# A change to a kernel

A Trainium2 kernel in Tile for eight cores. Each change is traced through the code before it is run; then its result is given, and at the end why.

## The inputs

From the reference program:

~~~python
kernel_name = 'mk_xattn_ffn_d1_seqx_r2_95a615'
~~~

The reference program's inputs, by name, type and shape, before any split over the cores:

~~~text
x: bfloat16 [1, 4096, 512]
ctx_1024: bfloat16 [1, 3202, 512]
L0_xattn_Wq: bfloat16 [512, 512]
L0_xattn_bq: bfloat16 [512]
L0_xattn_Wk: bfloat16 [512, 512]
L0_xattn_bk: bfloat16 [512]
L0_xattn_Wv: bfloat16 [512, 512]
L0_xattn_bv: bfloat16 [512]
L0_xattn_Wo: bfloat16 [512, 512]
L0_xattn_bo: bfloat16 [512]
L0_ffn_W_enc: bfloat16 [512, 1024]
L0_ffn_b_enc: bfloat16 [1024]
L0_ffn_W_s2c: bfloat16 [1024, 64]
L0_ffn_b_s2c: bfloat16 [64]
L0_ffn_Wr: bfloat16 [64, 8]
L0_ffn_br: bfloat16 [8]
L0_ffn_W1: bfloat16 [8, 64, 512]
L0_ffn_b1: bfloat16 [8, 512]
L0_ffn_W2: bfloat16 [8, 512, 64]
L0_ffn_b2: bfloat16 [8, 64]
L0_ffn_W_c2s: bfloat16 [64, 1024]
L0_ffn_b_c2s: bfloat16 [1024]
L0_ffn_W_dec: bfloat16 [1024, 512]
L0_ffn_b_dec: bfloat16 [512]
L0_ffn_ln_g: bfloat16 [512]
L0_ffn_ln_b: bfloat16 [512]
~~~

## The kernel

This version passes the check below.

~~~python
from concourse import mybir, bass
from concourse.masks import make_identity
BF = mybir.dt.bfloat16
F32 = mybir.dt.float32
ALU = mybir.AluOpType
ACTF = mybir.ActivationFunctionType
AX = mybir.AxisListType
SCALE = 32.0 ** -0.5
EPS = 1e-5
SH0, SH1, SH2 = 25.0, 38.0, 52.0
def input_shard_spec():
    return {}
def kernel(tc, ins, outs):
    nc = tc.nc
    out = outs[0]
    x, ctx = ins["x"], ins["ctx_1024"]
    W = {k.split("_", 2)[2]: ins[k] for k in ins if k.startswith("L0_")}
    with (
        tc.sbuf_pool(name="cst", bufs=1) as cst,
        tc.sbuf_pool(name="wk", bufs=2) as wk,
        tc.sbuf_pool(name="wf", bufs=2) as wf,
        tc.sbuf_pool(name="big", bufs=3) as big,
        tc.sbuf_pool(name="pp", bufs=4) as pp,
        tc.psum_pool(name="pS", bufs=3) as pS,
        tc.psum_pool(name="pX", bufs=1) as pX,
        tc.psum_pool(name="pO", bufs=1) as pO,
    ):
        build(tc, nc, out, x, ctx, W, cst, wk, wf, big, pp, pS, pX, pO)
def build(tc, nc, out, x, ctx, W, cst, wk, wf, big, pp, pS, pX, pO):
    V, A, G, T = nc.vector, nc.scalar, nc.gpsimd, nc.tensor
    MT = mybir.EngineType
    def mk(name, shape, dt=BF):
        return cst.tile(shape, dt, name=name)
    ident = mk("ident", [128, 128])
    wn = {}
    WT = {n: mk(f"{n}T", [128, 4, 512]) for n in ("Wk", "Wq", "Wv", "Wo")}
    def load_w(n, eng):
        wn[n] = big.tile([128, 4, 512], BF, name=f"{n}n", tag="big")
        eng.dma_start(out=wn[n][:], in_=W[n].rearrange("(m p) i -> p m i", p=128))
    man = tc.manual_schedule(engines={MT.PE, MT.Activation, MT.DVE, MT.Pool, MT.SP})
    man.__enter__()
    load_w("Wk", nc.scalar)
    pid = nc.sync.partition_id()
    xt = [mk(f"xt{t}", [128, 512]) for t in range(4)]
    ct = [mk(f"ct{t}", [128, 512]) for t in range(4)]
    def load_x(t):
        for b2 in range(2):
            nc.sync.dma_start(out=xt[t][64 * b2:64 * b2 + 64, :], in_=x[0, bass.ds(1024 * t + 512 * b2 + 64 * pid, 64), :])
    def load_c(t):
        if t < 3:
            nc.sync.dma_start(out=ct[t][:], in_=ctx[0, bass.ds(1024 * t + 128 * pid, 128), :])
        else:
            nc.sync.dma_start(out=ct[3][0:16, :], in_=ctx[0, bass.ds(3072 + 16 * pid, 16), :])
            nc.sync.dma_start(out=ct[3][16:18, :], in_=ctx[0, 3200:3202, :])
    def row1(ap):
        return ap.rearrange("(o n) -> o n", o=1)
    def bcast(t_, ap, n):
        nc.sync.dma_start(out=t_[:], in_=row1(ap[:]).broadcast_to([128, n]))
    load_x(0)
    load_c(0)
    e0 = mk("e0", [128, 512])
    V.memset(e0[:], 0.0)
    wrm = pX.tile([128, 512], F32, name="wrm", tag="XY")
    def warm(n):
        for _ in range(n):
            T.matmul(wrm[:], lhsT=e0[:, 128:256], rhs=e0[:], start=True, stop=True)
    one1 = mk("one1", [128, 1])
    V.memset(one1[:], 1.0)
    one1e = mk("one1e", [128, 1])
    A.activation(one1e[:], one1[:], ACTF.Exp, bias=-1.0)
    load_w("Wq", nc.scalar)
    ident_build(nc, ident)
    brow = {}
    for n in ("bk", "bq"):
        brow[n] = wf.tile([1, 512], BF, name=n + "r", tag="xn2" if n == "bk" else "xT2")
        nc.sync.dma_start(out=brow[n][:], in_=row1(W[n][:]))
    load_w("Wv", nc.sync)
    bvb = mk("bvb", [128, 512])
    bcast(bvb, W["bv"], 512)
    load_c(1)
    load_x(1)
    ones = mk("ones", [128, 32])
    V.memset(ones[:], 1.0)
    ones25 = mk("ones25", [128, 32])
    V.memset(ones25[:], 0.0)
    V.memset(ones25[0:2, :], 1.0)
    nhalf = mk("nhalf", [128, 1], F32)
    V.memset(nhalf[:], -0.5)
    stat = mk("stat", [128, 4], F32)
    msk = mk("msk", [128, 2, 64])
    G.memset(msk[:], 1.0)
    G.affine_select(msk[:].rearrange("p a (R i) -> p a R i", R=2), msk[:].rearrange("p a (R i) -> p a R i", R=2),
                    pattern=[[32, 2], [64, 2], [1, 32]], compare_op=ALU.is_ge, fill=0.0, base=0, channel_multiplier=-1)
    wenc = mk("wenc", [128, 4, 1024])
    ws2c = mk("ws2c", [128, 8, 64])
    w1a = mk("w1a", [65, 8, 512])
    w2 = mk("w2", [128, 32, 64])
    wc2s = mk("wc2s", [65, 1024])
    wdec = mk("wdec", [128, 8, 512])
    wra = mk("wra", [65, 8])
    bs2c = mk("bs2c", [64, 1])
    bs2cf = mk("bs2cf", [64, 1], F32)
    bob, gb, lbb = mk("bob", [128, 512]), mk("gb", [128, 512]), mk("lbb", [128, 512])
    rows = {n: mk(n, [128, ln]) for n, ln in (("benc", 1024), ("b2r", 512), ("bdec", 512))}
    gate_t = mk("gate_t", [128, 8])
    def late_loads():
        for t_ in rows.values():
            G.memset(t_[:], 0.0)
        sy = nc.sync
        load_w("Wo", sy)
        sy.dma_start(out=wenc[:], in_=W["W_enc"].rearrange("(k p) n -> p k n", p=128))
        load_c(2)
        load_x(2)
        sy.dma_start(out=rows["benc"][0:1, :], in_=row1(W["b_enc"][:]))
        sy.dma_start(out=ws2c[:], in_=W["W_s2c"].rearrange("(k p) n -> p k n", p=128))
        sy.dma_start(out=bs2c[:], in_=W["b_s2c"][:].rearrange("(n o) -> n o", o=1), allow_slow_non_contiguous=True)
        bcast(bob, W["bo"], 512)
        sy.dma_start(out=wra[0:64], in_=W["Wr"][:, :])
        sy.dma_start(out=wra[64:65], in_=row1(W["br"][:]))
        sy.dma_start(out=w1a[0:64], in_=W["W1"].rearrange("e m n -> m e n"))
        sy.dma_start(out=w1a[64:65], in_=W["b1"].rearrange("(o e) n -> o e n", o=1))
        sy.dma_start(out=w2[:], in_=W["W2"].rearrange("e (k p) n -> p (e k) n", p=128))
        sy.dma_start(out=rows["b2r"][0:1, :], in_=row1(W["b2"].rearrange("e m -> (e m)")))
        sy.dma_start(out=wc2s[0:64], in_=W["W_c2s"][:, :])
        sy.dma_start(out=wc2s[64:65], in_=row1(W["b_c2s"][:]))
        sy.dma_start(out=wdec[:], in_=W["W_dec"].rearrange("(k p) n -> p k n", p=128))
        sy.dma_start(out=rows["bdec"][0:1, :], in_=row1(W["b_dec"][:]))
        bcast(gb, W["ln_g"], 512)
        bcast(lbb, W["ln_b"], 512)
        load_x(3)
        load_c(3)
    evc = [0]
    def wtrans(n, eng=None):
        if n == "Wo":
            wop = big.tile([128, 4, 512], BF, name="wop", tag="big")
            for m in range(4):
                for h in range(2):
                    G.tensor_copy(wop[:, m, :].rearrange("p (a R c h) -> p h R a c", a=4, R=8, h=2)[:, h],
                                  wn[n][:, m, :].rearrange("p (R h a c) -> p h R a c", R=8, a=4, h=2)[:, h])
            yield 0.0, 0.0, 5.0
        for k in range(4):
            if n == "Wo":
                ps = pO.tile([128, 512], BF, name="ps_wt", tag="o")
            else:
                ps = pS.tile([128, 512], BF, name="ps_wt", tag="S")
            for m in range(4):
                src = wop if n == "Wo" else wn[n]
                T.transpose(ps[:, 128 * m:128 * m + 128], src[:, m, 128 * k:128 * k + 128], ident[:])
            o, i = WT[n][:, k, :], ps[:]
            if n in ("Wq", "Wk"):
                o = o.rearrange("p (m S c) -> p S m c", m=4, S=8)
                i = i.rearrange("p (S m c) -> p S m c", m=4, S=8)
            if n != "Wo" and k % 2:
                A.activation(o, i, ACTF.Copy)
            else:
                V.tensor_copy(o, i)
            yield 0.3, 0.6, 0.0
    bT = {n: mk(n + "T", [128, 4], F32) for n in ("bk", "bq")}
    def bias_t(n):
        bp = wf.tile([1, 512], BF, name=n + "p", tag="yg" if n == "bk" else "on")
        V.tensor_copy(bp[:].rearrange("p (m S c) -> p S m c", m=4, S=8), brow[n][:].rearrange("p (S m c) -> p S m c", m=4, S=8))
        ps = pO.tile([128, 4], F32, name="ps_b", tag="o")
        for m in range(4):
            T.matmul(ps[:, m:m + 1], lhsT=bp[:, 128 * m:128 * m + 128], rhs=one1[0:1, 0:1], start=(m == 0), stop=(m == 3), skip_group_check=True)
        V.tensor_copy(bT[n][:], ps[:])
    QT = [mk(f"QT{t}", [128, 2, 8, 32]) for t in range(4)]
    KT = [mk(f"KT{t}", [128, 8, 128 if t < 3 else 18]) for t in range(4)]
    VT = [mk(f"VT{t}", [128, 8, 64]) for t in range(3)] + [mk("VT3", [128, 64])]
    V25r = mk("V25r", [2, 8, 64])
    KT25 = mk("KT25", [128, 128])
    KT24 = mk("KT24", [128, 8, 16])
    V25 = mk("V25", [128, 64])
    V.memset(KT25[:], 0.0)
    V.memset(V25[:], 0.0)
    OR = [mk(f"OR{t}", [128, 4, 128]) for t in range(4)]
    LR = [mk(f"LR{t}", [128, 4, 128], F32) for t in range(4)]
    GT = [nc.dram_tensor(f"GT{t}", [8, 128, 512], BF) for t in range(3)] + [mk("GT3", [128, 8, 512])]
    shared = [t_[:] for t_ in (*QT, *KT, *VT, V25r, *OR, *LR, GT[3])] + [GT[t][:, :, :] for t in range(3)]
    def ln_stats(src, nm):
        st = wk.tile([128, 6], F32, name="st", tag="st")
        V.bn_stats(st[:], src)
        mv = wk.tile([128, 2], F32, name="mv", tag="mv" + nm)
        V.bn_aggr(mv[:], st[:])
        ve = wk.tile([128, 1], F32, name="ve", tag="ve")
        V.tensor_scalar(ve[:], mv[:, 1:2], EPS, None, ALU.add)
        rs = wk.tile([128, 1], F32, name="rs", tag="rs" + nm)
        G.tensor_tensor(rs[:], ve[:], nhalf[:], ALU.pow)
        return mv, rs
    win = [False]
    def transp(src, n, dst, pool, tag):
        if win[0]:
            pool, tag = pS, "S"
        ps = pool.tile([128, 4, 128], BF, name="ps_t", tag=tag)
        for k in range(4):
            T.transpose(ps[:, k, 0:n], src[0:n, 128 * k:128 * k + 128], ident[0:n, 0:n])
        V.tensor_copy(dst[:, :, 0:n], ps[:, :, 0:n])
    with tc.collective(replica_groups=[list(range(8))], shared_outs=shared, sems=16) as cc:
        sem_i = [0]
        def exchange(items):
            sem = cc.sems[sem_i[0]]
            sem_i[0] += 1
            tot = 0
            for o, i, pat, kind in items:
                sz = {"sizes": {"a": 4, "c": 8}} if "(a c) (S f)" in pat else {}
                tot += cc.remote_dma_broadcast_einops(o, i, remote_sem=sem, **{kind: pat}, **sz)
            cc.wait_inc(sem, tot, acquire=[it[0] for it in items])
        PQ = "R (S c) a f -> S (a c) R f"
        class Qkv:
            def __init__(self, t):
                self.t, self.nk = t, (128 if t < 3 else 18)
                self.early = t == 0
            def ps(self, shape, dt, nm):
                if self.early:
                    return pS.tile(shape, dt, name=nm, tag="S")
                return pO.tile(shape, dt, name=nm, tag="o")
            def c_t(self):
                self.cT = wk.tile([128, 4, 128], BF, name="cT", tag="cT")
                transp(ct[self.t], self.nk, self.cT, pO, "o")
            def k_mm(self):
                nk = self.nk
                self.ks = wk.tile([128, 4, 128], BF, name="ks", tag="ks")
                ps = self.ps([128, 4, 128], F32, "ps_k")
                for m in range(4):
                    for k in range(4):
                        T.matmul(ps[:, m, 0:nk], lhsT=WT["Wk"][:, k, 128 * m:128 * m + 128], rhs=self.cT[:, k, 0:nk],
                                 start=(m == 0 and k == 0), stop=(m == 3 and k == 3), skip_group_check=True)
                V.tensor_tensor(self.ks[:, :, 0:nk], ps[:, :, 0:nk], bT["bk"][:].unsqueeze(2).broadcast_to([128, 4, nk]), ALU.add)
            def ln(self):
                t = self.t
                mv, rs = ln_stats(xt[t][:], "q")
                self.xn = wk.tile([128, 512], BF, name="xn", tag="xn")
                V.tensor_scalar(self.xn[:], xt[t][:], mv[:, 0:1], rs[:], ALU.subtract, ALU.mult)
            def x_t(self):
                self.xT = wk.tile([128, 4, 128], BF, name="xT", tag="xT")
                transp(self.xn, 128, self.xT, pO, "o")
            def q_mm(self):
                self.qs = wk.tile([128, 4, 128], BF, name="qs", tag="qs")
                ps = self.ps([128, 4, 128], F32, "ps_q")
                for m in range(4):
                    for k in range(4):
                        T.matmul(ps[:, m, :], lhsT=WT["Wq"][:, k, 128 * m:128 * m + 128], rhs=self.xT[:, k, :],
                                 start=(m == 0 and k == 0), stop=(m == 3 and k == 3), skip_group_check=True)
                V.tensor_tensor(self.qs[:], ps[:], bT["bq"][:].unsqueeze(2).broadcast_to([128, 4, 128]), ALU.add)
            def v_mm(self):
                nk = self.nk
                self.vs = wk.tile([128, 512], BF, name="vs", tag="vs")
                ps = self.ps([128, 512], F32, "ps_v")
                for k in range(4):
                    T.matmul(ps[0:nk, :], lhsT=self.cT[:, k, 0:nk], rhs=WT["Wv"][:, k, :], start=(k == 0), stop=(k == 3))
                V.tensor_tensor(self.vs[0:nk, :], ps[0:nk, :], bvb[0:nk, :], ALU.add)
            def q_items(self):
                t = self.t
                return [(QT[t][64 * par:64 * par + 64, b], self.qs[:, :, 64 * b + 32 * par:64 * b + 32 * par + 32], PQ, "rearrange")
                        for b in range(2) for par in range(2)]
            def k_items(self):
                t = self.t
                return [(KT[t][64 * par:64 * par + 64], self.ks[:, :, 0:self.nk], PQ, "rearrange") for par in range(2)]
            def v_items(self):
                t = self.t
                if t < 3:
                    return [(VT[t][:], self.vs[:], "R p (S f) -> S p R f", "rearrange")]
                return [(VT[3][:], self.vs[0:16, :], "R p (S f) -> S (R p) f", "rearrange"),
                        (V25r[:], self.vs[16:18, :], "R p (S f) -> S p R f", "rearrange")]
            def steps(self, early=False):
                if not early:
                    self.c_t()
                    self.ln()
                    yield 0.3, 0.6, 0.7
                self.k_mm()
                yield 1.05, 0.9, 1.0, "w"
                self.x_t()
                yield 0.3, 0.6, 0.7
                self.q_mm()
                yield 1.05, 0.9, 0.3
                self.v_mm()
                exchange(self.k_items() + self.q_items() + self.v_items())
                yield 1.05, 0.9, 0.3
        def klhs(j, v):
            p = slice(32 * v, 32 * v + 32)
            if j == 25:
                return KT25[p, :]
            if j == 24:
                return KT24[p].rearrange("p R k -> p (R k)")
            return KT[j // 8][p, j % 8, :]
        def vlhs(j, h):
            f = slice(32 * h, 32 * h + 32)
            if j == 25:
                return V25[:, f]
            if j == 24:
                return VT[3][:, f]
            return VT[j // 8][:, j % 8, f]
        def prep24():
            V.tensor_copy(KT24[:], KT[3][:, :, 0:16])
            V.tensor_copy(KT25[:, 0:2], KT[3][:, 0, 16:18])
            V.tensor_copy(V25[0:2, :], V25r[:, 0, :])
        def qk_exp(b, chunks):
            t, q0 = b // 2, 256 * (b % 2)
            P = pp.tile([128, 2, 2, 512], BF, name="P", tag="P")
            Qf = QT[t][:].rearrange("p b R i -> p (b R i)")
            S = [pS.tile([128, 2, 512], F32, name=f"S{par}", tag="S") for par in range(2)]
            ncol = chunks[-1][2] + 256 - chunks[-1][1]
            for j, c0, o0, _m in chunks:
                n = 256 - c0
                for par in range(2):
                    for h in range(2):
                        v = 2 * par + h
                        T.matmul(S[par][:, h, o0:o0 + n], lhsT=klhs(j, v), rhs=Qf[32 * v:32 * v + 32, q0 + c0:q0 + 256],
                                 start=True, stop=True, skip_group_check=True)
            for par in range(2):
                if b == 0 and chunks[0][0] == 0:
                    A.activation(P[:, par, :, 0:64], S[par][:, :, 0:64], ACTF.Exp, bias=-SH0, scale=SCALE)
                    A.activation(P[:, par, :, 64:ncol], S[par][:, :, 64:ncol], ACTF.Exp, bias=-SH1, scale=SCALE)
                else:
                    A.activation(P[:, par, :, 0:ncol], S[par][:, :, 0:ncol], ACTF.Exp, bias=-(SH1 if b == 0 else SH2), scale=SCALE)
            for j, c0, o0, m_ in chunks:
                if m_:
                    V.tensor_tensor(P[:, :, :, o0:o0 + 64], P[:, :, :, o0:o0 + 64], msk[:].unsqueeze(2).broadcast_to([128, 2, 2, 64]), ALU.mult)
            return P
        def av(XY, P, chunks, first, last):
            for ci, (j, c0, o0, _m) in enumerate(chunks):
                n = 256 - c0
                st = first and ci == 0
                sp = last and ci == len(chunks) - 1
                on = ones25 if j == 25 else ones
                for q in range(4):
                    h = q % 2
                    T.matmul(XY[32 * q:32 * q + 32, :, c0:256], lhsT=(vlhs(j, h) if q < 2 else on[:]),
                             rhs=P[:, :, h, o0:o0 + n], start=st, stop=sp, skip_group_check=True)
        def groups_of(b):
            groups = []
            nf = min(4 * b, 24)
            for j in range(0, nf, 2):
                groups.append([(j, 0, 0, False), (j + 1, 0, 256, False)])
            if b < 6:
                groups.append([(4 * b, 0, 0, True), (4 * b + 1, 64, 256, True), (4 * b + 3, 192, 448, True)])
                groups.append([(4 * b + 2, 128, 0, True)])
            elif b == 6:
                groups.append([(24, 0, 0, True), (25, 64, 256, True)])
            else:
                groups.append([(24, 0, 0, False), (25, 0, 256, False)])
            return groups
        bufs = {}
        def evac(b, XY):
            t, b2 = b // 2, b % 2
            if b2 == 0:
                bufs[t] = (wk.tile([64, 8, 2, 2, 32], BF, name="os", tag="os"), wk.tile([128, 8, 2, 2, 32], F32, name="ls", tag="ls"))
            os_, ls_ = bufs[t]
            V.tensor_copy(os_[:, :, b2], XY[0:64].rearrange("p a (s i) -> p s a i", s=8))
            if b == 7:
                A.activation(ls_[64:128, :, b2], XY[64:128].rearrange("p a (s i) -> p s a i", s=8), ACTF.Copy)
            else:
                V.tensor_copy(ls_[64:128, :, b2], XY[64:128].rearrange("p a (s i) -> p s a i", s=8))
            if b2 == 1:
                PO = "R (a c) (S f) -> S (R c) a f"
                items = [(OR[t][h:128:2], os_[32 * h:32 * h + 32].rearrange("p s b a i -> p (s b a i)"), PO, "rearrange") for h in range(2)]
                items += [(LR[t][h:128:2], ls_[64 + 32 * h:96 + 32 * h].rearrange("p s b a i -> p (s b a i)"), PO, "rearrange") for h in range(2)]
                exchange(items)
        def ffn(t, tail=False):
            pcnt = [0]
            def ps1(shape, dt, nm):
                if tail or win[0]:
                    return pS.tile(shape, dt, name=nm, tag="S")
                return pO.tile(shape, dt, name=nm, tag="o")
            xb = wf.tile([128, 512], F32, name="xb", tag="xb")
            G.tensor_tensor(xb[:], xt[t][:], bob[:], ALU.add)
            rl = wf.tile([128, 128], F32, name="rl", tag="rl")
            on = wf.tile([128, 4, 128], BF, name="on", tag="on")
            V.reciprocal(rl[:], LR[t][:, 0])
            V.tensor_tensor(on[:], OR[t][:], rl[:].unsqueeze(1).broadcast_to([128, 4, 128]), ALU.mult)
            yield 0.0, 0.0, 2.2
            ps = ps1([128, 512], F32, "ps_o")
            for k in range(4):
                T.matmul(ps[:], lhsT=on[:, k, :], rhs=WT["Wo"][:, k, :], start=(k == 0), stop=(k == 3))
            x1 = wf.tile([128, 512], F32, name="x1", tag="x1")
            V.tensor_tensor(x1[:], ps[:], xb[:], ALU.add)
            mv, rs = ln_stats(x1[:], "f")
            xn = wf.tile([128, 512], BF, name="xn2", tag="xn2")
            V.tensor_scalar(xn[:], x1[:], mv[:, 0:1], rs[:], ALU.subtract, ALU.mult)
            G.tensor_tensor(x1[:], x1[:], lbb[:], ALU.add)
            jk = wf.tile([128, 128], F32, name="jk", tag="jk")
            V.scalar_tensor_tensor(jk[:], LR[t][:, 0], 1e-5, rl[:],
                                   ALU.mult, ALU.add, accum_out=stat[:, t:t + 1])
            yield 1.05, 1.0, 4.0, "w"
            xT = wf.tile([128, 4, 128], BF, name="xT2", tag="xT2")
            transp(xn, 128, xT, pS if tail else pO, "S" if tail else "o")
            yield 0.3, 0.6, 0.7
            def sigm(ps, sg, hf):
                th = wf.tile([128, 4, 128], BF, name="th", tag="th")
                A.activation(th[:], ps[:], ACTF.Tanh, scale=0.5)
                V.tensor_scalar(sg[:, 4 * hf:4 * hf + 4], th[:], 0.5, 0.5, ALU.mult, ALU.add)
            sg = wf.tile([128, 8, 128], BF, name="sge", tag="sge")
            for hf in range(2):
                ps = ps1([128, 4, 128], F32, "ps_e")
                for m4 in range(4):
                    m = 4 * hf + m4
                    for k in range(4):
                        T.matmul(ps[:, m4, :], lhsT=wenc[:, k, 128 * m:128 * m + 128], rhs=xT[:, k, :],
                                 start=(m4 == 0 and k == 0), stop=False, skip_group_check=True)
                    T.matmul(ps[:, m4, :], lhsT=rows["benc"][:, 128 * m:128 * m + 128], rhs=e0[:, 0:128], start=False, stop=(m4 == 3), skip_group_check=True)
                sigm(ps, sg, hf)
                yield 1.35, -1, -1, "w" if hf else None
            ps = ps1([64, 128], F32, "ps_s")
            for m in range(8):
                T.matmul(ps[:], lhsT=ws2c[:, m, :], rhs=sg[:, m, :], start=(m == 0), stop=(m == 7))
            ca = wf.tile([65, 128], BF, name="ca", tag="ca")
            V.memset(ca[64:65, :], 1.0)
            V.tensor_scalar(ca[0:64, :], ps[:], bs2cf[:], None, ALU.add)
            yield 0.55, 0.6, 0.8
            pr = ps1([128, 8], F32, "ps_r")
            T.matmul(pr[:], lhsT=ca[:], rhs=wra[:], start=True, stop=True)
            lg = wf.tile([128, 8], F32, name="lg", tag="lg")
            V.tensor_copy(lg[:], pr[:])
            hs = big.tile([128, 8, 512], BF, name="hs", tag="big")
            def w1(e):
                ph = ps1([128, 4, 128], F32, "ps_h")
                for m in range(4):
                    T.matmul(ph[:, m, :], lhsT=w1a[:, e, 128 * m:128 * m + 128], rhs=ca[:],
                             start=(m == 0), stop=(m == 3), skip_group_check=True)
                if tail and e % 2:
                    A.activation(hs[:, e, :], ph[:].rearrange("p m f -> p (m f)"), ACTF.Relu)
                else:
                    V.tensor_scalar(hs[:, e, :], ph[:].rearrange("p m f -> p (m f)"), 0.0, None, ALU.max)
            m8 = wf.tile([128, 8], F32, name="m8", tag="m8")
            V.max(m8[:], lg[:])
            ex = wf.tile([128, 8], F32, name="ex", tag="ex")
            V.tensor_scalar(ex[:], lg[:], m8[:, 0:1], None, ALU.subtract)
            yield 0.1, 0.5, 0.0, "w"
            g8 = wf.tile([128, 8], F32, name="g8", tag="g8")
            sm = wf.tile([128, 1], F32, name="sm", tag="sm")
            for e in range(8):
                w1(e)
                if e == 2:
                    A.activation(ex[:], ex[:], ACTF.Exp)
                if e == 4:
                    V.scalar_tensor_tensor(g8[:], lg[:], m8[:, 1:2], ex[:], ALU.is_ge, ALU.mult, accum_out=sm[:])
                    V.reciprocal(sm[:], sm[:])
                    V.tensor_scalar(g8[:], g8[:], sm[:], None, ALU.mult)
                yield 0.3, 0.85, 0.0, "w" if e < 7 else None
            py = ps1([128, 8, 64], F32, "ps_y")
            T.matmul(py[:], lhsT=e0[:, 0:128], rhs=rows["b2r"][:], start=True, stop=False, skip_group_check=True)
            for e in range(8):
                for m in range(4):
                    T.matmul(py[:, e, :], lhsT=hs[:, e, 128 * m:128 * m + 128], rhs=w2[:, 4 * e + m, :],
                             start=False, stop=(e == 7 and m == 3), skip_group_check=True)
                if e in (2, 5):
                    yield 0.55, None, 0.0
            yg = wf.tile([128, 8, 64], BF, name="yg", tag="yg")
            V.tensor_tensor(yg[:], py[:], g8[:].unsqueeze(2).broadcast_to([128, 8, 64]), ALU.mult)
            yield 0.45, 0.9, 1.1, "w"
            pe_ = ps1([64, 128], F32, "ps_eo")
            for e in range(8):
                T.matmul(pe_[:], lhsT=yg[:, e, :], rhs=ident[:], start=(e == 0), stop=(e == 7))
            ea = wf.tile([65, 128], BF, name="ea", tag="ea")
            V.memset(ea[64:65, :], 1.0)
            V.tensor_copy(ea[0:64, :], pe_[:])
            yield 0.55, 0.5, 0.7
            sg = wf.tile([128, 8, 128], BF, name="sgc", tag="sgc")
            for hf in range(2):
                ps = ps1([128, 4, 128], F32, "ps_c")
                for m4 in range(4):
                    m = 4 * hf + m4
                    T.matmul(ps[:, m4, :], lhsT=wc2s[:, 128 * m:128 * m + 128], rhs=ea[:],
                             start=(m4 == 0), stop=(m4 == 3), skip_group_check=True)
                sigm(ps, sg, hf)
                yield 0.3, -1, -1
            pd = ps1([128, 512], F32, "ps_d")
            T.matmul(pd[:], lhsT=e0[:, 0:128], rhs=rows["bdec"][:], start=True, stop=False)
            for m in range(8):
                T.matmul(pd[:], lhsT=sg[:, m, :], rhs=wdec[:, m, :], start=False, stop=(m == 7))
                if m in (2, 5):
                    yield 0.85, None, 0.0
            if not tail:
                dd = wf.tile([128, 512], F32, name="dd", tag="dd")
                V.tensor_copy(dd[:], pd[:])
                pd = dd
            mv, rs = ln_stats(pd[:], "d")
            dg = wf.tile([128, 512], F32, name="dg", tag="dg")
            V.scalar_tensor_tensor(dg[:], pd[:], mv[:, 0:1], gb[:], ALU.subtract, ALU.mult)
            ot = wf.tile([128, 512], BF, name="ot", tag="ot")
            V.scalar_tensor_tensor(ot[:], dg[:], rs[:], x1[:], ALU.mult, ALU.add)
            yield 0.8, 0.95, 3.9
            if t < 3:
                exchange([(GT[t][:, :, :], ot[:], "R p f -> S R p f", "repeat")])
            else:
                exchange([(GT[t][:], ot[:], "R p f -> S p R f", "repeat")])
            for b2 in range(2):
                r0 = 1024 * t + 512 * b2
                if t < 3:
                    nc.sync.dma_start(out=out[0, r0:r0 + 512, :].rearrange("(R r) f -> R r f", R=8), in_=GT[t][:, 64 * b2:64 * b2 + 64, :])
                else:
                    nc.sync.dma_start(out=out[0, r0:r0 + 512, :].rearrange("(R r) f -> r R f", R=8), in_=GT[t][64 * b2:64 * b2 + 64])
            yield 0.0, 0.0, 0.0
        def run(g):
            for _ in g:
                pass
        q0 = Qkv(0)
        warm(7)
        run(wtrans("Wk"))
        q0.c_t()
        bias_t("bk")
        q0.k_mm()
        exchange(q0.k_items())
        q0.ln()
        warm(2)
        run(wtrans("Wq"))
        q0.x_t()
        bias_t("bq")
        q0.q_mm()
        exchange(q0.q_items())
        run(wtrans("Wv"))
        q0.v_mm()
        exchange(q0.v_items())
        q1 = Qkv(1)
        q1.c_t()
        q1.ln()
        V.tensor_copy(e0[0:1, 0:128], one1[0:1, 0:1].broadcast_to([1, 128]))
        man.__exit__(None, None, None)
        tc.no_sync_barrier()
        late_loads()
        slots = [(b, gi, ch) for b in range(8) for gi, ch in enumerate(groups_of(b))]
        first_slot = {}
        for i, (b, gi, ch) in enumerate(slots):
            if gi == 0:
                first_slot[b] = i
        NS = len(slots)
        jobs = [
            [q1.steps(True), 0, 0.0],
            [wtrans("Wo"), 2, 0.0],
            [Qkv(2).steps(), first_slot[2] + 1, 0.0],
            [ffn(0), first_slot[2] + 3, 0.0, None, None],
            [Qkv(3).steps(), first_slot[4] + 1, 0.0],
            [ffn(1), first_slot[4] + 3, 0.0, None, None],
            [ffn(2), first_slot[6] + 3, 0.0, None, None],
        ]
        for jb in jobs:
            jb.extend([None] * (5 - len(jb)))
        jobs[6][4] = jobs[3]
        clk = {"pe": 0.0, "act": 0.0, "bank": 0.0}
        held = [None]
        def step(job):
            r = next(job[0], None)
            if r is None:
                print("job", jobs.index(job), "done", clk)
                job[0] = None
                held[0] = None
                return
            pe, hold, rdy = r[:3]
            job[3] = r[3] if len(r) > 3 else None
            clk["pe"] += pe
            if win[0]:
                job[2] = clk["pe"] + rdy
                return
            held[0] = job if hold is None else None
            if hold == -1:
                clk["act"] = max(clk["act"], clk["pe"]) + 0.5
                clk["bank"] = clk["act"] + 0.2
                job[2] = clk["act"] + 0.6
            else:
                if hold is not None:
                    clk["bank"] = clk["pe"] + hold
                job[2] = clk["pe"] + rdy
        def live(job, i):
            return job[0] is not None and i >= job[1] and (job[4] is None or job[4][0] is None)
        def side(i, limit, s_free=None):
            while clk["pe"] < limit:
                best = None
                for job in jobs:
                    if live(job, i) and (held[0] is job or held[0] is None):
                        at = max(job[2], clk["pe"], 0.0 if held[0] is job else clk["bank"])
                        if at < limit and (best is None or at < best[0] - 0.25):
                            best = (at, job)
                if best is None:
                    break
                clk["pe"] = best[0]
                step(best[1])
            if s_free is not None and held[0] is None:
                for job in jobs:
                    if live(job, i) and job[3] == "w" and job[2] <= max(clk["pe"], s_free):
                        clk["pe"] = max(clk["pe"], s_free)
                        win[0] = True
                        step(job)
                        win[0] = False
                        break
        prev = None
        XYs = {}
        e_prev = (0.0, 0.0)
        man = tc.manual_schedule(engines={MT.PE, MT.Activation})
        man.__enter__()
        for i, (b, gi, ch) in enumerate(slots):
            if b == 6 and gi == 0:
                prep24()
            P = qk_exp(b, ch)
            ncol = ch[-1][2] + 256 - ch[-1][1]
            nqk = sum(256 - c[1] for c in ch)
            clk["pe"] = max(clk["pe"], e_prev[0]) + 0.12 + nqk / 1950.0
            h = 0.06 + 2 * ncol / 1200.0
            s0 = max(clk["act"], clk["pe"])
            clk["act"] = s0 + 2 * h
            e_cur = (s0 + h, s0 + 2 * h)
            side(i, e_prev[1] - 0.2, e_prev[1])
            if prev is not None:
                pb, pgi, pch, pP, pl = prev
                if pgi == 0:
                    XYs[pb] = pX.tile([128, 2, 256], F32, name="XY", tag="XY")
                av(XYs[pb], pP, pch, pgi == 0, pl)
                clk["pe"] = max(clk["pe"], e_prev[1]) + 0.12 + 2 * sum(256 - c[1] for c in pch) / 1950.0
                if pl:
                    evac(pb, XYs[pb])
            e_prev = e_cur
            side(i, e_cur[1] - 0.55)
            last = i + 1 == NS or slots[i + 1][0] != b
            prev = (b, gi, ch, P, last)
            if i == 2:
                V.tensor_copy(bs2cf[:], bs2c[:])
        print("LEFT", [k for k, jb in enumerate(jobs) if jb[0] is not None], clk)
        pb, pgi, pch, pP, pl = prev
        av(XYs[pb], pP, pch, False, True)
        evac(pb, XYs[pb])
        for job in jobs:
            if job[0] is not None:
                n = 0
                for _ in job[0]:
                    n += 1
                print("left", n)
        wrm2 = pX.tile([128, 512], F32, name="wrm2", tag="XY")
        def warm2(n):
            for _ in range(n):
                T.matmul(wrm2[:], lhsT=e0[:, 128:256], rhs=e0[:], start=True, stop=True)
        g3 = ffn(3, True)
        next(g3)
        warm2(20)
        next(g3)
        warm2(12)
        run(g3)
        man.__exit__(None, None, None)
def ident_build(nc, ident):
    make_identity(nc, ident[:])
~~~

## The check

Each version is built for the chip and then run in the instruction-level simulator with its race detector on. The run must end, and the outputs must be finite and agree with the reference within bounds. A version can fail by a data race, a semaphore race, a deadlock, NaN or inf, wrong values, a read of memory that it has not written, or a refusal by the build. The simulator fills memory that was never written with NaN and refuses most reads of bytes that still belong to an earlier tile. Tile gives a tile its slot at its first write; tiles of one tag take their slots in the order in which the code first writes them, while other ready work may be reordered; a deadlock over slots is found when the kernel is built.

## Change 1, to the kernel above

~~~diff
--- before.py
+++ after.py
@@ -137,7 +137,7 @@
                 for h in range(2):
                     G.tensor_copy(wop[:, m, :].rearrange("p (a R c h) -> p h R a c", a=4, R=8, h=2)[:, h],
                                   wn[n][:, m, :].rearrange("p (R h a c) -> p h R a c", R=8, a=4, h=2)[:, h])
-            yield 0.0, 0.0, 5.0
+            yield 0.0, 0.0, 5.0, 0.35
         for k in range(4):
             if n == "Wo":
                 ps = pO.tile([128, 512], BF, name="ps_wt", tag="o")
@@ -154,7 +154,7 @@
                 A.activation(o, i, ACTF.Copy)
             else:
                 V.tensor_copy(o, i)
-            yield 0.3, 0.6, 0.0
+            yield 0.35, 0.6, 0.0, 0.35
     bT = {n: mk(n + "T", [128, 4], F32) for n in ("bk", "bq")}
     def bias_t(n):
         bp = wf.tile([1, 512], BF, name=n + "p", tag="yg" if n == "bk" else "on")
@@ -224,6 +224,8 @@
                     for k in range(4):
                         T.matmul(ps[:, m, 0:nk], lhsT=WT["Wk"][:, k, 128 * m:128 * m + 128], rhs=self.cT[:, k, 0:nk],
                                  start=(m == 0 and k == 0), stop=(m == 3 and k == 3), skip_group_check=True)
+                    if m == 1:
+                        yield 0.5, None, 0.0, 0.5
                 V.tensor_tensor(self.ks[:, :, 0:nk], ps[:, :, 0:nk], bT["bk"][:].unsqueeze(2).broadcast_to([128, 4, nk]), ALU.add)
             def ln(self):
                 t = self.t
@@ -240,6 +242,8 @@
                     for k in range(4):
                         T.matmul(ps[:, m, :], lhsT=WT["Wq"][:, k, 128 * m:128 * m + 128], rhs=self.xT[:, k, :],
                                  start=(m == 0 and k == 0), stop=(m == 3 and k == 3), skip_group_check=True)
+                    if m == 1:
+                        yield 0.5, None, 0.0, 0.5
                 V.tensor_tensor(self.qs[:], ps[:], bT["bq"][:].unsqueeze(2).broadcast_to([128, 4, 128]), ALU.add)
             def v_mm(self):
                 nk = self.nk
@@ -247,6 +251,8 @@
                 ps = self.ps([128, 512], F32, "ps_v")
                 for k in range(4):
                     T.matmul(ps[0:nk, :], lhsT=self.cT[:, k, 0:nk], rhs=WT["Wv"][:, k, :], start=(k == 0), stop=(k == 3))
+                    if k == 1:
+                        yield 0.5, None, 0.0, 0.5
                 V.tensor_tensor(self.vs[0:nk, :], ps[0:nk, :], bvb[0:nk, :], ALU.add)
             def q_items(self):
                 t = self.t
@@ -265,16 +271,16 @@
                 if not early:
                     self.c_t()
                     self.ln()
-                    yield 0.3, 0.6, 0.7
-                self.k_mm()
-                yield 1.05, 0.9, 1.0, "w"
+                    yield 0.3, 0.6, 0.7, 0.5
+                yield from self.k_mm()
+                yield 0.5, 0.9, 1.0, "w", 0.3
                 self.x_t()
-                yield 0.3, 0.6, 0.7
-                self.q_mm()
-                yield 1.05, 0.9, 0.3
-                self.v_mm()
+                yield 0.3, 0.6, 0.7, 0.5
+                yield from self.q_mm()
+                yield 0.5, 0.9, 0.3, 0.5
+                yield from self.v_mm()
                 exchange(self.k_items() + self.q_items() + self.v_items())
-                yield 1.05, 0.9, 0.3
+                yield 0.5, 0.9, 0.3, 0.3
         def klhs(j, v):
             p = slice(32 * v, 32 * v + 32)
             if j == 25:
@@ -367,10 +373,12 @@
             on = wf.tile([128, 4, 128], BF, name="on", tag="on")
             V.reciprocal(rl[:], LR[t][:, 0])
             V.tensor_tensor(on[:], OR[t][:], rl[:].unsqueeze(1).broadcast_to([128, 4, 128]), ALU.mult)
-            yield 0.0, 0.0, 2.2
+            yield 0.0, 0.0, 2.2, 0.55
             ps = ps1([128, 512], F32, "ps_o")
             for k in range(4):
                 T.matmul(ps[:], lhsT=on[:, k, :], rhs=WT["Wo"][:, k, :], start=(k == 0), stop=(k == 3))
+                if k == 1 and not tail:
+                    yield 0.55, None, 0.0, 0.55
             x1 = wf.tile([128, 512], F32, name="x1", tag="x1")
             V.tensor_tensor(x1[:], ps[:], xb[:], ALU.add)
             mv, rs = ln_stats(x1[:], "f")
@@ -380,10 +388,10 @@
             jk = wf.tile([128, 128], F32, name="jk", tag="jk")
             V.scalar_tensor_tensor(jk[:], LR[t][:, 0], 1e-5, rl[:],
                                    ALU.mult, ALU.add, accum_out=stat[:, t:t + 1])
-            yield 1.05, 1.0, 4.0, "w"
+            yield 0.55, 1.0, 4.0, "w", 0.3
             xT = wf.tile([128, 4, 128], BF, name="xT2", tag="xT2")
             transp(xn, 128, xT, pS if tail else pO, "S" if tail else "o")
-            yield 0.3, 0.6, 0.7
+            yield 0.3, 0.6, 0.7, 0.45
             def sigm(ps, sg, hf):
                 th = wf.tile([128, 4, 128], BF, name="th", tag="th")
                 A.activation(th[:], ps[:], ACTF.Tanh, scale=0.5)
@@ -397,15 +405,20 @@
                         T.matmul(ps[:, m4, :], lhsT=wenc[:, k, 128 * m:128 * m + 128], rhs=xT[:, k, :],
                                  start=(m4 == 0 and k == 0), stop=False, skip_group_check=True)
                     T.matmul(ps[:, m4, :], lhsT=rows["benc"][:, 128 * m:128 * m + 128], rhs=e0[:, 0:128], start=False, stop=(m4 == 3), skip_group_check=True)
+                    if m4 < 3 and not tail:
+                        yield 0.38, None, 0.0, 0.4
                 sigm(ps, sg, hf)
-                yield 1.35, -1, -1, "w" if hf else None
+                if hf:
+                    yield 0.38, -1, -1, "w", 0.55
+                else:
+                    yield 0.38, -1, -1, 0.4
             ps = ps1([64, 128], F32, "ps_s")
             for m in range(8):
                 T.matmul(ps[:], lhsT=ws2c[:, m, :], rhs=sg[:, m, :], start=(m == 0), stop=(m == 7))
             ca = wf.tile([65, 128], BF, name="ca", tag="ca")
             V.memset(ca[64:65, :], 1.0)
             V.tensor_scalar(ca[0:64, :], ps[:], bs2cf[:], None, ALU.add)
-            yield 0.55, 0.6, 0.8
+            yield 0.55, 0.6, 0.8, 0.1
             pr = ps1([128, 8], F32, "ps_r")
             T.matmul(pr[:], lhsT=ca[:], rhs=wra[:], start=True, stop=True)
             lg = wf.tile([128, 8], F32, name="lg", tag="lg")
@@ -424,7 +437,7 @@
             V.max(m8[:], lg[:])
             ex = wf.tile([128, 8], F32, name="ex", tag="ex")
             V.tensor_scalar(ex[:], lg[:], m8[:, 0:1], None, ALU.subtract)
-            yield 0.1, 0.5, 0.0, "w"
+            yield 0.1, 0.5, 0.0, "w", 0.35
             g8 = wf.tile([128, 8], F32, name="g8", tag="g8")
             sm = wf.tile([128, 1], F32, name="sm", tag="sm")
             for e in range(8):
@@ -435,25 +448,28 @@
                     V.scalar_tensor_tensor(g8[:], lg[:], m8[:, 1:2], ex[:], ALU.is_ge, ALU.mult, accum_out=sm[:])
                     V.reciprocal(sm[:], sm[:])
                     V.tensor_scalar(g8[:], g8[:], sm[:], None, ALU.mult)
-                yield 0.3, 0.85, 0.0, "w" if e < 7 else None
+                if e < 7:
+                    yield 0.35, 0.85, 0.0, "w", 0.35
+                else:
+                    yield 0.35, 0.85, 0.0, 0.5
             py = ps1([128, 8, 64], F32, "ps_y")
             T.matmul(py[:], lhsT=e0[:, 0:128], rhs=rows["b2r"][:], start=True, stop=False, skip_group_check=True)
             for e in range(8):
                 for m in range(4):
                     T.matmul(py[:, e, :], lhsT=hs[:, e, 128 * m:128 * m + 128], rhs=w2[:, 4 * e + m, :],
                              start=False, stop=(e == 7 and m == 3), skip_group_check=True)
-                if e in (2, 5):
-                    yield 0.55, None, 0.0
+                if e in (1, 3, 5):
+                    yield 0.45, None, 0.0, 0.45
             yg = wf.tile([128, 8, 64], BF, name="yg", tag="yg")
             V.tensor_tensor(yg[:], py[:], g8[:].unsqueeze(2).broadcast_to([128, 8, 64]), ALU.mult)
-            yield 0.45, 0.9, 1.1, "w"
+            yield 0.45, 0.9, 1.1, "w", 0.55
             pe_ = ps1([64, 128], F32, "ps_eo")
             for e in range(8):
                 T.matmul(pe_[:], lhsT=yg[:, e, :], rhs=ident[:], start=(e == 0), stop=(e == 7))
             ea = wf.tile([65, 128], BF, name="ea", tag="ea")
             V.memset(ea[64:65, :], 1.0)
             V.tensor_copy(ea[0:64, :], pe_[:])
-            yield 0.55, 0.5, 0.7
+            yield 0.55, 0.5, 0.7, 0.35
             sg = wf.tile([128, 8, 128], BF, name="sgc", tag="sgc")
             for hf in range(2):
                 ps = ps1([128, 4, 128], F32, "ps_c")
@@ -462,13 +478,13 @@
                     T.matmul(ps[:, m4, :], lhsT=wc2s[:, 128 * m:128 * m + 128], rhs=ea[:],
                              start=(m4 == 0), stop=(m4 == 3), skip_group_check=True)
                 sigm(ps, sg, hf)
-                yield 0.3, -1, -1
+                yield 0.35, -1, -1, 0.35 if hf == 0 else 0.5
             pd = ps1([128, 512], F32, "ps_d")
             T.matmul(pd[:], lhsT=e0[:, 0:128], rhs=rows["bdec"][:], start=True, stop=False)
             for m in range(8):
                 T.matmul(pd[:], lhsT=sg[:, m, :], rhs=wdec[:, m, :], start=False, stop=(m == 7))
-                if m in (2, 5):
-                    yield 0.85, None, 0.0
+                if m in (0, 2, 4, 6):
+                    yield 0.55, None, 0.0, 0.55
             if not tail:
                 dd = wf.tile([128, 512], F32, name="dd", tag="dd")
                 V.tensor_copy(dd[:], pd[:])
@@ -478,7 +494,7 @@
             V.scalar_tensor_tensor(dg[:], pd[:], mv[:, 0:1], gb[:], ALU.subtract, ALU.mult)
             ot = wf.tile([128, 512], BF, name="ot", tag="ot")
             V.scalar_tensor_tensor(ot[:], dg[:], rs[:], x1[:], ALU.mult, ALU.add)
-            yield 0.8, 0.95, 3.9
+            yield 0.3, 0.95, 3.9, 0.0
             if t < 3:
                 exchange([(GT[t][:, :, :], ot[:], "R p f -> S R p f", "repeat")])
             else:
@@ -498,17 +514,17 @@
         run(wtrans("Wk"))
         q0.c_t()
         bias_t("bk")
-        q0.k_mm()
+        run(q0.k_mm())
         exchange(q0.k_items())
         q0.ln()
         warm(2)
         run(wtrans("Wq"))
         q0.x_t()
         bias_t("bq")
-        q0.q_mm()
+        run(q0.q_mm())
         exchange(q0.q_items())
         run(wtrans("Wv"))
-        q0.v_mm()
+        run(q0.v_mm())
         exchange(q0.v_items())
         q1 = Qkv(1)
         q1.c_t()
@@ -534,6 +550,7 @@
         ]
         for jb in jobs:
             jb.extend([None] * (5 - len(jb)))
+            jb.append(0.3)
         jobs[6][4] = jobs[3]
         clk = {"pe": 0.0, "act": 0.0, "bank": 0.0}
         held = [None]
@@ -545,7 +562,8 @@
                 held[0] = None
                 return
             pe, hold, rdy = r[:3]
-            job[3] = r[3] if len(r) > 3 else None
+            job[3] = len(r) > 3 and r[3] == "w"
+            job[5] = r[-1] if len(r) > 3 else 0.3
             clk["pe"] += pe
             if win[0]:
                 job[2] = clk["pe"] + rdy
@@ -567,7 +585,7 @@
                 for job in jobs:
                     if live(job, i) and (held[0] is job or held[0] is None):
                         at = max(job[2], clk["pe"], 0.0 if held[0] is job else clk["bank"])
-                        if at < limit and (best is None or at < best[0] - 0.25):
+                        if at + job[5] <= limit and (best is None or at < best[0] - 0.25):
                             best = (at, job)
                 if best is None:
                     break
@@ -575,7 +593,7 @@
                 step(best[1])
             if s_free is not None and held[0] is None:
                 for job in jobs:
-                    if live(job, i) and job[3] == "w" and job[2] <= max(clk["pe"], s_free):
+                    if live(job, i) and job[3] and job[2] <= max(clk["pe"], s_free):
                         clk["pe"] = max(clk["pe"], s_free)
                         win[0] = True
                         step(job)
@@ -597,7 +615,7 @@
             s0 = max(clk["act"], clk["pe"])
             clk["act"] = s0 + 2 * h
             e_cur = (s0 + h, s0 + 2 * h)
-            side(i, e_prev[1] - 0.2, e_prev[1])
+            side(i, e_prev[1] + 0.1, e_prev[1])
             if prev is not None:
                 pb, pgi, pch, pP, pl = prev
                 if pgi == 0:
@@ -607,7 +625,7 @@
                 if pl:
                     evac(pb, XYs[pb])
             e_prev = e_cur
-            side(i, e_cur[1] - 0.55)
+            side(i, e_cur[1] - 0.42)
             last = i + 1 == NS or slots[i + 1][0] != b
             prev = (b, gi, ch, P, last)
             if i == 2:
~~~

### Trace

1. The diff in order.
   - `wtrans`: new yield numbers only.
   - `k_mm`, `q_mm`, `v_mm`: now generators that yield in the middle of an accumulation (pO tag "o", one slot; pS for t=0).
   - `steps`: `yield from` and new costs.
   - `ffn`: mid-accumulation yields in ps_o, ps_e, ps_y and ps_d, with new costs.
   - Prologue: `run(q0.k_mm())` and likewise for q and v.
   - `jobs`: a field `job[5]`, the needed room.
   - `step`, `side`: "w" test, `at + job[5] <= limit`, limits +0.1 and -0.42.
   - No semaphore, shape or pool changes.

2. Does the tuple format hold? Every "w" yield left in the kernel now has five entries, so `r[-1]` is a number. Three-entry yields take 0.3. Each job list is padded to 5 and then gets entry 5. No type error follows.

3. Are the converted methods always driven? q0 goes through `run(...)` and the others through `yield from`. `k_items` reads `self.ks` only after the generator is exhausted. Closed.

4. Can a window step (`win[0]`) stop in mid-accumulation without setting `held`? Steps that follow a "w" yield are x_t/transp, ps_s, w1(e) and pe_. None contains a mid yield, so window steps end whole.

5. In `ffn(3, True)`, the ps_o and ps_e yields are gated by `not tail`. The two `next(g3)` calls stop where they did before; `run(g3)` drives the rest.

6. Program order depends on the model clock, so it has to be run. A full group costs qk 0.383, av 0.645, ACT 1.827. Slots: b=0 0-1, b=1 2-5, b=2 6-11, b=3 12-19, b=4 20-29, b=5 30-41, b=6 42-54, b=7 55-67.
   Qkv(1) must emit its exchange before slot 6. Slot 0: pe 0.383, limit 1.789; both k halves run, pe 1.383, ready 2.383. Slot 2: x_t in the window, ready 4.237. Slot 3: q halves at 4.533 and 5.709, bank 7.109. Slot 4: v half at 7.535. Slot 5: 8.221+0.5=8.721 against limit 8.717+0.1=8.817, so v ends and the exchange is emitted. In time by 0.1.

7. Qkv(2) must come before slot 20. wtrans("Wo") takes slots 6-8, c_t slot 8, k slots 9 and 10, x_t window slot 12, q slot 13, v slots 14 and 15. In time.

8. Qkv(3) must come before slot 42, and ffn(0) has the lower index and wins ties. c_t slot 21. ffn(0)'s first ps_e half ends in slot 23 with bank=act+0.2 and its own ready=act+0.6, so Qkv(3) is 0.4 earlier, beyond the 0.25 rule, and takes both k halves in slot 24. x_t window slot 27, both q halves slot 28. w1 and ps_y hold slots 30-37, pe_ slot 38, ps_c half 0 slot 39 (act 71.510, bank 71.710, ready 72.110). Slot 40: Qkv(3) starts at 71.710, v halves end at 72.210 and 72.710, limit 72.916. The exchange is emitted two slots early.

9. While a mid yield is pending, `held[0] = job if hold is None else None` and `held[0] is job or held[0] is None` keep other jobs off pO's only slot. That guard lives in `side`. Does anything bypass it? The leftover loop `for job in jobs: if job[0] is not None: ... for _ in job[0]` runs unfinished jobs in index order and does not look at `held`. So the state after slot 67 matters.

10. ffn(0) to its end, and ffn(1). Slot 42: ffn(0) ps_c half 1. Slot 43: ffn(1) both ps_o halves, ready 81.99. Slots 44-48: ffn(0)'s five ps_d pieces, one per slot, ready 90.67. ffn(1): x window slot 49, ps_e half 0 slots 50-51, act 93.631. Slot 52: ffn(0) emits its exchange and ends; ffn(2) becomes live (`jobs[6][4] = jobs[3]`) and does its first, PE-free step; ffn(1) begins ps_e half 1, ending in slot 54 (bank 99.598, ready 99.998).

11. Slot 55: ffn(2) may start at 99.598, 0.4 before ffn(1), and runs both ps_o halves to 100.698. Slot 56: ffn(1) ps_s in the window. Slot 57: ps_r, w1(0), w1(1); slots 58-60 w1(2) to w1(7). Slot 61: ffn(2) x in the window, ready 111.36. ffn(1) ps_y: slot 62 two pieces, slots 63 and 64 one each, ready 118.03. Slot 65: pe_ (pe 118.860). Slot 66: ps_c half 0 at 120.136, pe 120.486, act 121.818, bank 122.018, ffn(1) ready 122.418.

12. Slot 67: qk brings pe to 120.869, act to 123.645; av gives pe=121.318+0.645=121.963; the limit is 123.225. ffn(1) could start at 122.418. ffn(2) can start its ps_e half 0 at 122.018, and 122.018 < 122.418-0.25, so ffn(2) is chosen. Its pieces m4=0, 1, 2 end at 122.398, 122.778 and 123.158 (each start plus 0.45 or 0.4 fits; the third reaches 123.178). The fourth needs 123.558 and does not fit. The loop ends with `held[0]` = ffn(2), three of four ps_e blocks written, and `sigm` not yet emitted.

13. The leftover loop reaches ffn(1) (index 5) first. Its next code is the second `ps = ps1([128, 4, 128], F32, "ps_c")`; `tail` and `win[0]` are false, so it is pO tag "o". pO has `bufs=1`, and the slot belongs to ffn(2)'s ps_e. That tile is released only after its m4=3 matmuls on PE and the Tanh on Activation. Both are emitted afterwards, when the loop reaches ffn(2). `tc.manual_schedule(engines={MT.PE, MT.Activation})` is still open and keeps PE in written order. So PE's ps_c matmul waits for a release that depends on later PE instructions: a cycle.

14. Could the earlier code meet this? There a whole ps_e half was one step, so no ps_e tile could stay open when `side` stopped. The new `yield 0.38, None, 0.0, 0.4` opens the gap.

15. How sensitive is it? The choice in slot 67 rests on the fixed 0.4 gap between bank and ready after a `-1` yield, and the fourth piece misses by 0.33. Comparisons within 0.01 (slots 36, 37, 63 and 64 among them) shift earlier pieces, so slot alignment is the main uncertainty.

16. Forecast: exchanges stay in order during the loop and no wrong operand appears, but at the drain one pO slot is wanted by ffn(1) while half-built ffn(2) holds it. A slot deadlock is expected, found at the build and before any run.

Verdict before the run: it deadlocks (chance of passing: 13 in 100).

### Result

The version deadlocked.

~~~text
concourse.bass_interp.DeadlockException: Deadlock detected!
Tile ea_3195 (needed by I-3196, InstMemset from kernel.py::470) is waiting for a slot of tag 'ea' (without tag= or offset=, a tile's tag is its name) of pool 'wf' (bufs=2); all of that tag's slots are held by ea_2638, ea_2912.
Tile ps_c_2724 (needed by I-2725, InstMatmult from kernel.py::478) is waiting for a slot of tag 'o' of pool 'pO' (bufs=1); all of that tag's slots are held by ps_e_2693.
If the tiles on a line above must be live at the same time, raise bufs= for their tag or give some of them another tag.
Core 0, ins I-2726, InstMatmult from kernel.py::478 deadlocked waiting for instruction I-2725, InstMatmult from kernel.py::478 to start in instruction I-2726
Core 0, ins I-2727, InstMatmult from kernel.py::478 deadlocked waiting for instruction I-2725, InstMatmult from kernel.py::478 to start in instruction I-2727
Core 0, ins I-2730, InstActivation from kernel.py::397 deadlocked waiting for instruction I-2725, InstMatmult from kernel.py::478 to complete in instruction I-2730
Core 0, ins I-2730, InstActivation from kernel.py::397 deadlocked waiting for instruction I-2727, InstMatmult from kernel.py::478 to complete in instruction I-2730
Core 0, ins I-2730, InstActivation from kernel.py::397 deadlocked waiting for instruction I-2728, InstMatmult 
~~~

## Trying a fix

Steps 12 and 13 found this fault: `ps_c_2724` is ffn(1)'s second tile, and `ps_e_2693` is the tile that ffn(2) leaves at three of four blocks. The `ea_3195` line is likely ffn(3) waiting behind it. The drain must first finish whatever `held[0]` names.

~~~diff
--- before.py
+++ after.py
@@ -635,4 +635,6 @@
         av(XYs[pb], pP, pch, False, True)
         evac(pb, XYs[pb])
+        while held[0] is not None:
+            step(held[0])
         for job in jobs:
             if job[0] is not None:
~~~

One `step` emits ffn(2)'s m4=3 matmuls and its Tanh before ffn(1)'s ps_c, and its -1 yield clears `held[0]`. Index order then resumes with no accumulation open in pO. ffn(1) and ffn(2) fit the two wf slots per tag, as in the loop, and no semaphore is added. The remaining risk is a fault hidden by the failed build, such as Qkv(1)'s exchange, which is early by only 0.1. Chance of passing: 88 in 100.

The patched version passed the check.

The pass confirms that finishing the held job first removes the slot cycle, and that the failed build hid no second fault that the check can see; the patched version was not run on a chip. It does not show that three blocks were written, but the `while` loop serves any number. The patch cures the fault: change 1 stays whole, no wait is added, and all it gives up is strict index order for the held job's pending pieces at the drain.

## Why change 1 failed

The rule is slot release plus fixed engine order, from Tile's rules and the code: a tile's slot is freed only after all its accesses, and here some were written behind the instruction that wanted the slot. Before change 1 the same loop stood, and each ps_e half was one step; ps_y and ps_d could already pause, so there only the model clock's outcome protected the drain.

On a chip. The build stops while the instructions are being ordered, so no program exists and nothing reaches a chip.

The trace in hindsight. The forecast of a slot deadlock was right. Step 13 decided it, and the passing patched version, which differs only in draining the held job first, bears it out. Recounted: slot 67's limit is 123.225, pieces end at 122.398, 122.778 and 123.158, and the fourth needs 123.558, a miss of 0.333; slots 0 to 5 of step 6 also recompute. The long clock run of steps 7 to 11 was checked only in part; the result settles step 15's doubt that a ps_e was open. Step 14 covers ps_e only, leaving aside the older pauses in ps_y and ps_d. The `ea` line was not foreseen.

To carry over. When a change adds yields between a tile's first write and its last use, and other jobs can want a slot of the same tag, check every loop that resumes those generators, the final drain included. Where the engine keeps its written order, as PE does here under `tc.manual_schedule`, it must keep the other jobs off while no slot is free, or finish the open tile first.
